# A change to a kernel

A Trainium2 kernel in Tile for eight cores. Each change is traced through the code before it is run; then its result is given, and at the end why.

## The inputs

From the reference program:

~~~python
kernel_name = 'mk_perceiver_d1_seqx_r4_b5f8c8'
~~~

The reference program's inputs, by name, type and shape, before any split over the cores:

~~~text
x: bfloat16 [64, 32, 256]
ctx_768: bfloat16 [64, 257, 192]
L0_xattn_Wq: bfloat16 [256, 256]
L0_xattn_bq: bfloat16 [256]
L0_xattn_Wk: bfloat16 [192, 256]
L0_xattn_bk: bfloat16 [256]
L0_xattn_Wv: bfloat16 [192, 256]
L0_xattn_bv: bfloat16 [256]
L0_xattn_Wo: bfloat16 [256, 256]
L0_xattn_bo: bfloat16 [256]
L0_attn_W: bfloat16 [256, 256]
L0_attn_proj: bfloat16 [256]
L0_attn_concat_w: bfloat16 [256, 512]
L0_attn_concat_b: bfloat16 [256]
L0_ffn_Wg: bfloat16 [8, 256]
L0_ffn_W1: bfloat16 [8, 1024, 256]
L0_ffn_b1: bfloat16 [8, 1024]
L0_ffn_Wo: bfloat16 [256, 512]
L0_ffn_bo: bfloat16 [256]
~~~

## The kernel

This version passes the check below.

~~~python
import ml_dtypes
import numpy as np
import concourse.bass as bass
import concourse.tile as tile
from concourse import mybir
F32 = mybir.dt.float32
BF = mybir.dt.bfloat16
U32 = mybir.dt.uint32
I32 = mybir.dt.int32
AF = mybir.ActivationFunctionType
OP = mybir.AluOpType
EN = mybir.EngineType
GROUPS = [list(range(8))]
NEG = -1e30
def input_shard_spec():
    ax = ("core_a", "core_b", "hbm")
    return {
        "x": (ax, None, None),
        "ctx_768": (ax, None, None),
        "L0_ffn_W1": (ax, None, None),
        "L0_ffn_b1": (ax, None),
        "L0_ffn_Wo": (ax, None),
        "L0_attn_concat_w": (ax, None),
    }
def _table():
    b = np.zeros((128, 408), np.float32)
    p = np.arange(128)
    def tt(i):
        return 8 * ((i // 8) % 8) + 2 * ((i % 8) // 2) + i // 64
    b[:, 0:128] = np.eye(128)
    b[:, 128:136] = np.where(p[:, None] // 16 == np.arange(8)[None, :], 0.25, 0.0)
    pn = ((p % 32) // 2) * 8 + (p // 32) * 2 + p % 2
    b[p, 136 + pn] = 1.0
    t, al = tt(p), p % 2
    b[:, 264:392] = np.where((t[None, :] < t[:, None]) & (al[None, :] == al[:, None]), 0.0, NEG)
    b[:, 392:396] = np.where((p[:, None] // 16) % 4 == np.arange(4)[None, :], 0.25, 0.0)
    b[:, 396:404] = np.arange(8)[None, :]
    b[:, 404] = -0.5
    b[:, 405] = 1.0
    return b.astype(ml_dtypes.bfloat16)
def kernel(tc, ins, outs):
    nc = tc.nc
    x, ctxd = ins["x"], ins["ctx_768"]
    out = outs[0]
    V, S, T, P, SY = nc.vector, nc.scalar, nc.tensor, nc.gpsimd, nc.sync
    btd = nc.inline_tensor(_table(), name="btab")
    with tc.sbuf_pool(name="sb", bufs=1) as sb, tc.sbuf_pool(name="wk", bufs=3) as wk, tc.psum_pool(name="ps", bufs=1) as pp:
        cnt = {"tp": 0, "mm": 0}
        def tp(i=None):
            if i is None:
                i = cnt["tp"] % 2
                cnt["tp"] += 1
            return pp.tile([128, 1024], BF, tag=f"tp{i}", name="tp")
        def mm(i=None):
            if i is None:
                i = cnt["mm"] % 2
                cnt["mm"] += 1
            return pp.tile([128, 512], F32, tag=f"mm{i}", name="mm")
        def big():
            return pp.tile([128, 2, 512], F32, tag="S", name="S", bufs=2)
        warm = sb.tile([1, 8], F32, name="warm")
        V.memset(warm[:], 0.0)
        S.activation(warm[:], warm[:], AF.Exp)
        xn = sb.tile([128, 2, 256], BF, name="xn")
        for h in range(2):
            SY.dma_start(out=xn[:, h], in_=x[:, :, :].rearrange("(b s) q c -> s b q c", s=2)[h])
        idb = sb.tile([128, 408], BF, name="idb")
        SY.dma_start(out=idb[:], in_=btd[:, :])
        ident = idb[:, 0:128]
        ind8 = idb[:, 128:136]
        perm = idb[:, 136:264]
        cmask = idb[:, 264:392]
        onec = idb[:, 405:406]
        rows = sb.tile([4, 128], BF, name="rows")
        rows2 = sb.tile([4, 128], BF, name="rows2")
        for i, (rt, nm) in enumerate([(rows, "L0_xattn_bq"), (rows, "L0_xattn_bk")]):
            P.dma_start(out=rt[2 * (i % 2):2 * (i % 2) + 2, :], in_=ins[nm][:].rearrange("(a b) -> a b", b=128))
        ctx = sb.tile([128, 8, 384], BF, name="ctx")
        def load_ctx(h):
            SY.dma_start(out=ctx[:, 4 * h:4 * h + 4],
                         in_=ctxd[:, 0:256, :].rearrange("(b s) (p k) c -> s p b (k c)", k=2, s=2)[h])
        wq = sb.tile([128, 2, 256], BF, name="wq")
        S.dma_start(out=wq[:], in_=ins["L0_xattn_Wq"][:, :].rearrange("(k p) n -> p k n", p=128))
        load_ctx(0)
        wkv1 = sb.tile([128, 2, 2, 256], BF, name="wkv1")
        wkv2 = sb.tile([128, 2, 256], BF, name="wkv2")
        def load_kv(i, nm):
            w = ins[nm][:, :]
            S.dma_start(out=wkv1[:, i], in_=bass.AP(w.tensor, w.offset, [[256, 128], [64 * 256, 2], [1, 256]]))
        load_kv(0, "L0_xattn_Wk")
        ctail = sb.tile([8, 192], BF, name="ctail")
        P.dma_start(out=ctail[:], in_=ctxd[:, 256, :])
        w1n = sb.tile([128, 2, 4, 256], BF, name="w1n")
        SY.dma_start(out=w1n[:], in_=ins["L0_ffn_W1"][0, :, :].rearrange("(a p h) d -> p a h d", a=2, h=4))
        load_kv(1, "L0_xattn_Wv")
        b1n = sb.tile([128, 2, 4], BF, name="b1n")
        P.dma_start(out=b1n[:], in_=ins["L0_ffn_b1"][0, :].rearrange("(a p h) -> p a h", a=2, h=4))
        wos = sb.tile([32, 512], BF, name="wos")
        S.dma_start(out=wos[:], in_=ins["L0_ffn_Wo"][:, :])
        cws = sb.tile([32, 512], BF, name="cws")
        S.dma_start(out=cws[:], in_=ins["L0_attn_concat_w"][:, :])
        load_ctx(1)
        for i, (rt, nm) in enumerate([(rows2, "L0_xattn_bv"), (rows2, "L0_attn_proj")]):
            P.dma_start(out=rt[2 * (i % 2):2 * (i % 2) + 2, :], in_=ins[nm][:].rearrange("(a b) -> a b", b=128))
        wg = sb.tile([8, 256], BF, name="wg")
        P.dma_start(out=wg[:], in_=ins["L0_ffn_Wg"][:, :])
        wox = sb.tile([128, 2, 256], BF, name="wox")
        SY.dma_start(out=wox[:], in_=ins["L0_xattn_Wo"][:, :].rearrange("(k p) n -> p k n", p=128))
        brow = sb.tile([128, 3, 256], BF, name="brow")
        wat = sb.tile([128, 2, 256], BF, name="wat")
        def load_brow(i, nm):
            SY.dma_start(out=brow[:, i], in_=ins[nm][:].rearrange("(o n) -> o n", o=1).to_broadcast([128, 256]))
        load_brow(0, "L0_xattn_bo")
        SY.dma_start(out=wat[:], in_=ins["L0_attn_W"][:, :].rearrange("(k p) n -> p k n", p=128))
        load_brow(1, "L0_ffn_bo")
        load_brow(2, "L0_attn_concat_b")
        ft = sb.tile([128, 13], F32, name="ft")
        iota8 = ft[:, 4:12]
        mhalf = ft[:, 12:13]
        def layernorm(src, dst, n):
            st = wk.tile([128, 2, 6], F32, name="st")
            mv = wk.tile([128, 2, 2], F32, name="mv")
            rs = wk.tile([128, 2, 1], F32, name="rs")
            for i in range(n):
                V.bn_stats(st[:, i], src[:, i])
                V.bn_aggr(mv[:, i], st[:, i])
            V.tensor_scalar(mv[:, 0:n, 1:2], mv[:, 0:n, 1:2], 1e-5, None, OP.add)
            P.tensor_tensor(rs[:, 0:n], mv[:, 0:n, 1:2], mhalf.unsqueeze(1).to_broadcast([128, n, 1]), OP.pow)
            for i in range(n):
                V.tensor_scalar(dst[:, i], src[:, i], mv[:, i, 0:1], rs[:, i, 0:1], OP.subtract, OP.mult)
        cols = sb.tile([128, 8], F32, name="cols")
        xl = sb.tile([128, 2, 256], BF, name="xl")
        xlT = sb.tile([128, 2, 256], BF, name="xlT")
        qT = sb.tile([128, 2, 256], BF, name="qT")
        qbd = sb.tile([128, 2, 4, 256], BF, name="qbd")
        def queries():
            V.tensor_copy(ft[:], idb[:, 392:405])
            layernorm(xn, xl, 2)
            t = tp()
            T.transpose(t[:, 0:4], rows[:, :], ident[0:4, 0:4])
            V.tensor_copy(cols[:, 0:4], t[:, 0:4])
            t1 = tp()
            for s in range(2):
                for k in range(2):
                    T.transpose(t1[:, k * 256 + s * 128:k * 256 + s * 128 + 128], xl[:, s, k * 128:k * 128 + 128], ident)
            V.tensor_copy(xlT[:].rearrange("p a b -> p (a b)"), t1[:, 0:512])
            for f in range(2):
                m = mm()
                for k in range(2):
                    T.matmul(m[:, 0:256], wq[:, k, f * 128:f * 128 + 128], xlT[:, k, :], start=(k == 0), stop=(k == 1))
                S.activation(qT[:, f], m[:, 0:256], AF.Identity, bias=cols[:, f:f + 1])
        def spread(i):
            V.tensor_copy(wkv2[0:64, i], wkv1[64:128, i, 1])
            V.tensor_copy(wkv2[64:128, i], wkv1[0:64, i, 0])
        def query_blocks():
            for h in range(4):
                V.tensor_scalar(qbd[:, :, h, :], qT[:], ft[:, h:h + 1], None, OP.mult)
        cT1 = sb.tile([128, 2, 8, 128], BF, name="cT1")
        cT2 = sb.tile([128, 8, 128], BF, name="cT2")
        kT = sb.tile([128, 2, 2, 8, 128], BF, name="kT")
        vv = sb.tile([128, 8, 2, 16, 17], BF, name="vv")
        P.memset(vv[:, :, :, :, 16:17], 1.0)
        pT = sb.tile([128, 8, 2, 2, 2, 4, 32], BF, name="pT")
        rall = sb.tile([128, 2, 256], BF, name="rall")
        ys = [sb.tile([128, 256], BF, name=f"ys{s}") for s in range(2)]
        den = sb.tile([128, 2, 16], F32, name="den")
        def keys(s):
            b0 = 4 * s
            t = tp()
            for k in range(2):
                for b in range(4):
                    T.transpose(t[:, k * 512 + b * 128:k * 512 + b * 128 + 128], ctx[:, b0 + b, k * 256:k * 256 + 128], ident)
            V.tensor_copy(cT1[:, :, b0:b0 + 4, :], t[:].rearrange("p (k b n) -> p k b n", k=2, b=4))
            t = tp()
            for b in range(4):
                T.transpose(t[:, b * 128:b * 128 + 128], ctx[:, b0 + b, 128:256], ident)
            V.tensor_copy(cT2[:, b0:b0 + 4, :], t[:, 0:512].rearrange("p (b n) -> p b n", b=4))
        def key_proj(s):
            b0 = 4 * s
            for f in range(2):
                ms = big()
                for k in range(2):
                    T.matmul(ms[:, k], wkv1[:, 0, k, f * 128:f * 128 + 128], cT1[:, k, b0:b0 + 4, :], start=True, stop=False)
                for k in range(2):
                    T.matmul(ms[:, k], wkv2[64 * k:64 * k + 64, 0, f * 128:f * 128 + 128], cT2[64 * k:64 * k + 64, b0:b0 + 4, :], start=False, stop=True)
                S.activation(kT[:, f, :, b0:b0 + 4, :], ms[:].rearrange("p k (b n) -> p k b n", b=4), AF.Identity, bias=cols[:, 2 + f:3 + f])
        def scores(b):
            sc = big()
            for k in range(2):
                for f in range(2):
                    for g in range(2):
                        T.matmul(sc[:, g, (2 * k + f) * 128:(2 * k + f) * 128 + 128],
                                 kT[64 * g:64 * g + 64, f, k, b, :],
                                 qbd[64 * g:64 * g + 64, f, :, b * 32:b * 32 + 32], start=True, stop=True)
            S.activation(pT[:, b].rearrange("p a b c d e -> p a (b c d e)"), sc[:], AF.Exp)
        def values(b):
            ms = [mm(), mm()]
            for k in range(2):
                for j in range(2):
                    T.matmul(ms[k][:, j * 256:j * 256 + 256], cT1[:, k, b + j, :], wkv1[:, 1, k, :], start=True, stop=False)
                    T.matmul(ms[k][:, j * 256:j * 256 + 256], cT2[64 * k:64 * k + 64, b + j, :], wkv2[64 * k:64 * k + 64, 1, :], start=False, stop=True)
            for k in range(2):
                V.tensor_copy(vv[:, b:b + 2, k, :, 0:16], ms[k][:].rearrange("p (b h d) -> p b h d", b=2, h=16))
        part = [[sb.tile([128, 16, 16], dt, name=f"{nm}{s}") for nm, dt in (("otl", F32), ("oo", BF))] for s in range(2)]
        def attend(s):
            b0 = 4 * s
            otl, oo = part[s]
            mt = mm()
            T.matmul(mt[:, 0:256], ct1[:, b0:b0 + 4, :], wkv1[:, 1, 0, :], start=True, stop=False)
            T.matmul(mt[:, 0:256], ct2[:, b0:b0 + 4, :], wkv2[0:64, 1, :], start=False, stop=True)
            V.tensor_tensor(otl[:], mt[:, 0:256].rearrange("p (h d) -> p h d", h=16), ptl[:, s].unsqueeze(2).to_broadcast([128, 16, 16]), OP.mult)
            mo = mm()
            for h in range(16):
                f, g, hh = h // 8, (h // 4) % 2, h % 4
                for k in range(2):
                    for b in range(4):
                        T.matmul(mo[32 * b:32 * b + 32, h * 17:h * 17 + 17], pT[:, b0 + b, g, k, f, hh, :], vv[:, b0 + b, k, h, :],
                                 start=(k == 0), stop=(k == 1), tile_position=(0, 32 * b))
            mo3 = mo[:, 0:272].rearrange("p (h d) -> p h d", h=16)
            V.tensor_tensor(den[:, s], mo3[:, :, 16], ptl[:, s], OP.add)
            rden = wk.tile([128, 16], F32, name="rden")
            V.reciprocal(rden[:], den[:, s])
            V.tensor_tensor(otl[:], otl[:], mo3[:, :, 0:16], OP.add)
            V.tensor_tensor(oo[:], otl[:], rden[:].unsqueeze(2).to_broadcast([128, 16, 16]), OP.mult)
        def project(s):
            otl, oo = part[s]
            t = tp()
            for f in range(2):
                T.transpose(t[:, f * 128:f * 128 + 128], oo[:, 8 * f:8 * f + 8, :], ident)
            oT = wk.tile([128, 2, 16, 4, 2], BF, name="oT")
            for f in range(2):
                V.tensor_scalar(oT[:, f], t[:, f * 128:f * 128 + 128].rearrange("p (b s a) -> p s b a", b=4, a=2), cols[:, 4 + f:5 + f], None, OP.add)
            my = mm()
            for f in range(2):
                T.matmul(my[:, 0:256], oT[:, f], wox[:, f, :], start=(f == 0), stop=False)
            T.matmul(my[:, 0:256], perm, xn[:, s], start=False, stop=True)
            V.tensor_tensor(ys[s][:], my[:, 0:256], brow[:, 0, :], OP.add)
        pack = sb.tile([128, 2304], BF, name="pack")
        w1m = sb.tile([128, 2, 4, 256], BF, name="w1m")
        wall = sb.tile([128, 8, 2304], BF, name="wall")
        def w1_shift():
            for a in range(2):
                for h in range(4):
                    V.tensor_scalar(w1m[:, a, h], w1n[:, a, h], w1n[:, a, h, 255:256], None, OP.subtract)
            V.tensor_copy(w1m[:, :, :, 255], b1n[:])
        def w1_flip(k):
            t = tp()
            for a in range(2):
                for h in range(4):
                    T.transpose(t[:, a * 512 + h * 128:a * 512 + h * 128 + 128], w1m[:, a, h, k * 128:k * 128 + 128], ident)
            V.tensor_copy(pack[:, k * 1024:k * 1024 + 1024], t[:])
        def small_flip():
            t = tp()
            for c in range(4):
                T.transpose(t[:, c * 32:c * 32 + 32], cws[:, c * 128:c * 128 + 128], ident[0:32, 0:32])
            for h in range(4):
                T.transpose(t[:, 128 + h * 32:160 + h * 32], wos[:].rearrange("d (p h) -> d h p", h=4)[:, h, :], ident[0:32, 0:32])
            V.tensor_copy(pack[:, 2048:2304], t[:, 0:256])
        def send_weights():
            with tc.collective(replica_groups=GROUPS, shared_outs=[wall[:]], sems=1, stream="w") as cc:
                cc.remote_dma_broadcast_einops(wall[:], pack[:], remote_sem=cc.sems[0], repeat="R p f -> S p R f")
                cc.wait_inc(cc.sems[0], 16, acquire=[wall[:]])
        ct1 = sb.tile([128, 8, 32], BF, name="ct1")
        ct2 = sb.tile([64, 8, 32], BF, name="ct2")
        ktl = sb.tile([128, 2, 8], BF, name="ktl")
        prod = sb.tile([128, 2, 8, 32], BF, name="prod")
        ptl = sb.tile([128, 2, 16], F32, name="ptl")
        def tail_keys():
            t2 = tp()
            T.transpose(t2[:, 0:8], ctail[:, 0:128], ident[0:8, 0:8])
            T.transpose(t2[0:64, 8:16], ctail[:, 128:192], ident[0:8, 0:8])
            for dst, src in ((ct1[:], t2[:, 0:8]), (ct2[:], t2[0:64, 8:16])):
                n = dst.shape[0]
                V.tensor_copy(dst.rearrange("p (s b) q -> p s b q", s=2),
                              src.rearrange("p (b s) -> p s b", s=2).unsqueeze(3).to_broadcast([n, 2, 4, 32]))
            m = mm()
            for f in range(2):
                T.matmul(m[:, f * 8:f * 8 + 8], wkv1[:, 0, 0, f * 128:f * 128 + 128], ct1[:, :, 0], start=True, stop=False)
                T.matmul(m[:, f * 8:f * 8 + 8], wkv2[0:64, 0, f * 128:f * 128 + 128], ct2[:, :, 0], start=False, stop=True)
            for f in range(2):
                V.tensor_scalar(ktl[:, f], m[:, f * 8:f * 8 + 8], cols[:, 2 + f:3 + f], None, OP.add)
            for f in range(2):
                V.tensor_tensor(prod[:, f], qT[:, f].rearrange("p (b q) -> p b q", q=32),
                                ktl[:, f].unsqueeze(2).to_broadcast([128, 8, 32]), OP.mult)
        def tail_scores():
            m = mm()
            for s in range(2):
                for f in range(2):
                    T.matmul(m[:, s * 16 + f * 8:s * 16 + f * 8 + 8], prod[:, f, 4 * s:4 * s + 4, :], ind8, start=True, stop=True)
            S.activation(ptl[:].rearrange("p s h -> p (s h)"), m[:, 0:32], AF.Exp)
        prep = sb.tile([128, 2, 128], BF, name="prep")
        wgm = sb.tile([8, 256], BF, name="wgm")
        wgT = sb.tile([128, 2, 8], BF, name="wgT")
        def small_prep():
            V.tensor_scalar(wgm[:], wg[:], wg[:, 255:256], None, OP.subtract)
            V.memset(wgm[:, 255:256], 0.0)
            t = tp()
            T.transpose(t[:, 16:20], rows2[:, :], ident[0:4, 0:4])
            for k in range(2):
                T.transpose(t[:, k * 8:k * 8 + 8], wgm[:, k * 128:k * 128 + 128], ident[0:8, 0:8])
            V.tensor_copy(cols[:, 4:8], t[:, 16:20])
            V.tensor_copy(wgT[:].rearrange("p a b -> p (a b)"), t[:, 0:16])
            V.tensor_copy(prep[:], cols[:, 6:8].unsqueeze(2).to_broadcast([128, 2, 128]))
        with tc.manual_schedule(engines={EN.PE, EN.DVE, EN.Activation, EN.Pool}):
            queries()
            keys(0)
            spread(0)
            query_blocks()
            key_proj(0)
            tail_keys()
            scores(0)
            w1_shift()
            tail_scores()
            w1_flip(0)
            scores(1)
            w1_flip(1)
            small_flip()
            send_weights()
            spread(1)
            scores(2)
            values(0)
            scores(3)
            keys(1)
            key_proj(1)
            values(2)
            small_prep()
            scores(4)
            attend(0)
            scores(5)
            values(4)
            scores(6)
            project(0)
            scores(7)
            values(6)
            attend(1)
            project(1)
        okf = wk.tile([128, 32], F32, name="okf")
        oks = wk.tile([128, 32], F32, name="oks")
        okc = wk.tile([128, 1], F32, name="okc")
        okb = wk.tile([128, 1], BF, name="okb")
        den2 = den[:].rearrange("p s h -> p (s h)")
        V.tensor_scalar(okf[:], den2, 1e-20, None, OP.is_ge)
        V.scalar_tensor_tensor(oks[:], den2, 1e30, okf[:], OP.is_le, OP.mult, accum_out=okc[:])
        V.tensor_copy(okb[:], okc[:])
        m = mm()
        T.matmul(m[0:1, 0:1], okb[:], onec, start=True, stop=True)
        oki = sb.tile([1, 1], I32, name="oki")
        V.tensor_copy(oki[:], m[0:1, 0:1])
        good = nc.values_load(oki[0:1, 0:1], min_val=0, max_val=4096)
        with tc.If(good < 4096):
            for b in range(8):
                s, bl = b // 4, b % 4
                for f in range(2):
                    for g in range(2):
                        r = slice(64 * g, 64 * g + 64)
                        qc = wk.tile([128, 4, 32], BF, name="qc")
                        V.tensor_copy(qc[r], qbd[r, f, :, b * 32:b * 32 + 32])
                        sc = big()
                        for k in range(2):
                            T.matmul(sc[:, 0, k * 128:k * 128 + 128], qc[r].rearrange("p a b -> p (a b)"), kT[r, f, k, b, :], start=True, stop=True)
                        T.matmul(sc[:, 0, 256:257], qc[r].rearrange("p a b -> p (a b)"), ktl[r, f, b:b + 1], start=True, stop=True)
                        sl = wk.tile([128, 257], F32, name="sl")
                        V.tensor_scalar(sl[:], sc[:, 0, 0:257], 10000.0, -10000.0, OP.min, OP.max)
                        nm = wk.tile([128, 1], F32, name="nmx")
                        V.tensor_reduce(nm[:], sl[:], mybir.AxisListType.X, OP.max, negate=True)
                        pe = wk.tile([128, 257], BF, name="pe")
                        S.activation(pe[:], sl[:], AF.Exp, bias=nm[:])
                        t = tp()
                        for k in range(2):
                            T.transpose(t[:, k * 128:k * 128 + 128], pe[:, k * 128:k * 128 + 128], ident)
                            V.tensor_copy(pT[:, b, g, k, f].rearrange("p a b -> p (a b)"), t[:, k * 128:k * 128 + 128])
                        for hh in range(4):
                            h = f * 8 + g * 4 + hh
                            V.tensor_copy(ptl[32 * bl:32 * bl + 32, s, h:h + 1], pe[32 * hh:32 * hh + 32, 256:257])
            for s in range(2):
                attend(s)
                project(s)
        for s in range(2):
            with tc.collective(replica_groups=GROUPS, shared_outs=[rall[64 * s:64 * s + 64]], sems=1) as cc:
                cc.remote_dma_broadcast_einops(rall[64 * s:64 * s + 64], ys[s][:], remote_sem=cc.sems[0],
                                               rearrange="R (S t q) c -> S (R q) t c", sizes={"t": 2})
                cc.wait_inc(cc.sems[0], 16, acquire=[rall[64 * s:64 * s + 64]])
        xf, xfT, x3, x3b, comb, gls = [], [], [], [], [], []
        def over_time(s):
            xa = sb.tile([128, 1, 256], BF, name=f"xa{s}")
            layernorm(rall[:, s:s + 1], xa, 1)
            t = tp(s)
            for k in range(2):
                T.transpose(t[:, k * 128:k * 128 + 128], xa[:, 0, k * 128:k * 128 + 128], ident)
            xaT = sb.tile([128, 2, 128], BF, name=f"xaT{s}")
            V.tensor_copy(xaT[:].rearrange("p a b -> p (a b)"), t[:, 0:256])
            m = mm(s)
            for f in range(2):
                for k in range(2):
                    T.matmul(m[:, f * 128:f * 128 + 128], wat[:, k, f * 128:f * 128 + 128], xaT[:, k, :], start=(k == 0), stop=(k == 1))
            hp = sb.tile([128, 2, 128], BF, name=f"hp{s}")
            S.activation(hp[:].rearrange("p a b -> p (a b)"), m[:, 0:256], AF.Tanh)
            m = mm(s)
            for k in range(2):
                T.matmul(m[:, 0:128], prep[:, k, :], hp[:, k, :], start=(k == 0), stop=(k == 1))
            lg = sb.tile([128, 128], F32, name=f"lg{s}")
            V.tensor_tensor(lg[:], m[:, 0:128], cmask, OP.add)
            mx = sb.tile([128, 1], F32, name=f"mx{s}")
            V.tensor_reduce(mx[:], lg[:], mybir.AxisListType.X, OP.max, negate=True)
            at = sb.tile([128, 128], BF, name=f"at{s}")
            rsum = sb.tile([128, 1], F32, name=f"rsum{s}")
            S.activation(at[:], lg[:], AF.Exp, bias=mx[:], accum_out=rsum[:])
            V.reciprocal(rsum[:], rsum[:])
            an = sb.tile([128, 128], BF, name=f"an{s}")
            V.tensor_scalar(an[:], at[:], rsum[:], None, OP.mult)
            t = tp(s)
            T.transpose(t[:, 0:128], an[:], ident)
            aT = sb.tile([128, 128], BF, name=f"aT{s}")
            V.tensor_copy(aT[:], t[:, 0:128])
            m = mm(s)
            for k in range(2):
                T.matmul(m[:, k * 128:k * 128 + 128], xa[:, 0, k * 128:k * 128 + 128], aT[:], start=True, stop=True)
            cxT = sb.tile([128, 2, 128], BF, name=f"cxT{s}")
            V.tensor_copy(cxT[:].rearrange("p a b -> p (a b)"), m[:, 0:256])
            m = mm(s)
            for c in range(4):
                src = xaT if c < 2 else cxT
                T.matmul(m[:, 0:256], src[:, c % 2, :], wall[:, :, 2048 + c * 32:2080 + c * 32],
                         start=(c == 0), stop=(c == 3))
            x3_ = sb.tile([128, 1, 256], F32, name=f"x3{s}")
            V.tensor_tensor(x3_[:, 0], m[:, 0:256], brow[:, 2, :], OP.add)
            ot = sb.tile([128, 256], F32, name=f"ot{s}")
            S.activation(ot[:], x3_[:, 0], AF.Tanh)
            for h in range(2):
                V.tensor_copy(ot[64 * h:64 * h + 2], xa[64 * h:64 * h + 2, 0])
            V.tensor_tensor(x3_[:, 0], ot[:], rall[:, s], OP.add)
            xf_ = sb.tile([128, 1, 256], BF, name=f"xf{s}")
            layernorm(x3_, xf_, 1)
            x3b_ = sb.tile([128, 256], F32, name=f"x3b{s}")
            P.tensor_tensor(x3b_[:], x3_[:, 0], brow[:, 1, :], OP.add)
            V.memset(xf_[:, :, 255:256], 1.0)
            t = tp(s)
            for k in range(2):
                T.transpose(t[:, k * 128:k * 128 + 128], xf_[:, 0, k * 128:k * 128 + 128], ident)
            xfT_ = sb.tile([128, 2, 128], BF, name=f"xfT{s}")
            V.tensor_copy(xfT_[:].rearrange("p a b -> p (a b)"), t[:, 0:256])
            m = mm(s)
            for k in range(2):
                T.matmul(m[:, 0:8], xfT_[:, k, :], wgT[:, k, :], start=(k == 0), stop=(k == 1))
            gl = sb.tile([128, 8], F32, name=f"gl{s}")
            V.tensor_copy(gl[:], m[:, 0:8])
            m8 = wk.tile([128, 8], F32, name="m8")
            i8 = wk.tile([128, 8], U32, name="i8")
            V.max(m8[:], gl[:])
            V.max_index(i8[:], m8[:], gl[:])
            i2 = wk.tile([128, 2], F32, name="i2")
            V.tensor_copy(i2[:], i8[:, 0:2])
            nm = wk.tile([128, 1], F32, name="nm")
            V.tensor_scalar(nm[:], m8[:, 0:1], -1.0, None, OP.mult)
            ge = wk.tile([128, 8], F32, name="ge")
            zz = wk.tile([128, 1], F32, name="zz")
            S.activation(ge[:], gl[:], AF.Exp, bias=nm[:], accum_out=zz[:])
            sel = wk.tile([128, 8], F32, name="sel")
            V.tensor_scalar(sel[:], iota8, i2[:, 0:1], None, OP.is_equal)
            V.scalar_tensor_tensor(sel[:], iota8, i2[:, 1:2], sel[:], OP.is_equal, OP.add)
            s12 = wk.tile([128, 1], F32, name="s12")
            V.tensor_tensor(sel[:], sel[:], ge[:], OP.mult)
            V.tensor_reduce(s12[:], sel[:], mybir.AxisListType.X, OP.add)
            V.scalar_tensor_tensor(s12[:], zz[:], 1e-9, s12[:], OP.mult, OP.add)
            V.reciprocal(s12[:], s12[:])
            cb = sb.tile([128, 8], F32, name=f"comb{s}")
            V.tensor_scalar(cb[:], sel[:], s12[:], None, OP.mult)
            return xfT_, x3b_, cb
        chain = [over_time(0), over_time(1)]
        for s in range(2):
            xfT_, x3b_, cb = chain[s]
            acc = None
            for e in range(8):
                ab = big()
                for h in (1, 0):
                    for k in range(2):
                        T.matmul(ab[:, h], xfT_[:, k, :], wall[:, e, k * 1024 + h * 512:k * 1024 + h * 512 + 512],
                                 start=(k == 0), stop=(k == 1))
                sg = wk.tile([128, 512], BF, name="sg")
                S.activation(sg[:], ab[:, 1], AF.Sigmoid)
                gg = wk.tile([128, 512], BF, name="gg")
                V.scalar_tensor_tensor(gg[:], ab[:, 0], cb[:, e:e + 1], sg[:], OP.mult, OP.mult)
                if acc is None:
                    acc = gg
                else:
                    nacc = wk.tile([128, 512], BF, name="acc")
                    V.tensor_tensor(nacc[:], acc[:], gg[:], OP.add)
                    acc = nacc
            t = tp(s)
            for h in range(4):
                T.transpose(t[:, h * 128:h * 128 + 128], acc[:, h * 128:h * 128 + 128], ident)
            gT = wk.tile([128, 4, 128], BF, name="gT")
            V.tensor_copy(gT[:].rearrange("p a b -> p (a b)"), t[:, 0:512])
            m = mm(s)
            for h in range(4):
                T.matmul(m[:, 0:256], gT[:, h], wall[:, :, 2176 + h * 32:2208 + h * 32], start=(h == 0), stop=(h == 3))
            yo = wk.tile([128, 256], BF, name="yo")
            V.tensor_tensor(yo[:], m[:, 0:256], x3b_[:], OP.add)
            gat = sb.tile([128, 8, 256], BF, name=f"gat{s}")
            with tc.collective(replica_groups=GROUPS, shared_outs=[gat[:]], sems=1) as cc:
                cc.remote_dma_broadcast_einops(gat[:], yo[:], remote_sem=cc.sems[0], repeat="R p f -> S p R f")
                cc.wait_inc(cc.sems[0], 16, acquire=[gat[:]])
            for hs in range(2):
                for al in range(2):
                    eng = SY if al == 0 else S
                    dst = out[:, :, :].rearrange("(t u) (j v a) c -> u v a t j c", u=2, v=2, a=2)[hs, s, al]
                    eng.dma_start(out=dst, in_=gat[64 * hs + al:64 * hs + 64:2])
~~~

## The check

Each version is built for the chip and then run in the instruction-level simulator with its race detector on. The run must end, and the outputs must be finite and agree with the reference within bounds. A version can fail by a data race, a semaphore race, a deadlock, NaN or inf, wrong values, a read of memory that it has not written, or a refusal by the build. The simulator fills memory that was never written with NaN and refuses most reads of bytes that still belong to an earlier tile. Tile gives a tile its slot at its first write; tiles of one tag take their slots in the order in which the code first writes them, while other ready work may be reordered; a deadlock over slots is found when the kernel is built. The race detector takes semaphore waits and drains, with what follows from them, as order. Queue order serves between TensorE's matmuls and transposes, except in the row-tile case below; on another engine it does not order a compute instruction's write after an earlier compute instruction's read, whatever the distance. It also counts as data races, when nothing orders them, two engines on one PSUM bank and 32-partition quadrant, reads included; two matmuls from different row tiles of one tiling mode into one bank and quadrant; and two Pool instructions in which different Q7 cores both read or both write the same 16 partitions, the cores being counted from each operand's start partition. A wait on an engine's compute instruction covers its earlier compute instructions. Most reads of SBUF or PSUM bytes last written under another tensor's name are refused, padding included.

## Change 1, to the kernel above

~~~diff
--- before.py
+++ after.py
@@ -55,9 +55,20 @@
             if i is None:
                 i = cnt["mm"] % 2
                 cnt["mm"] += 1
-            return pp.tile([128, 512], F32, tag=f"mm{i}", name="mm")
+            return pp.tile([128, 384], F32, tag=f"mm{i}", name="mm")
         def big():
             return pp.tile([128, 2, 512], F32, tag="S", name="S", bufs=2)
+        zf = sb.tile([128, 512], BF, name="zf")
+        V.memset(zf[:], 0.0)
+        def keep_busy(n, cols=128):
+            if cols > 128:
+                t = big()
+                for _ in range(n):
+                    T.matmul(t[:, 0, 0:cols], zf[:, 0:128], zf[:, 0:cols], start=True, stop=True)
+                return
+            t = pp.tile([128, 128], F32, tag=f"fill{cnt['mm'] % 2}", name="fill")
+            for _ in range(n):
+                T.matmul(t[:, 0:cols], zf[:, 0:128], zf[:, 0:cols], start=True, stop=True)
         warm = sb.tile([1, 8], F32, name="warm")
         V.memset(warm[:], 0.0)
         S.activation(warm[:], warm[:], AF.Exp)
@@ -100,10 +111,11 @@
         cws = sb.tile([32, 512], BF, name="cws")
         S.dma_start(out=cws[:], in_=ins["L0_attn_concat_w"][:, :])
         load_ctx(1)
-        for i, (rt, nm) in enumerate([(rows2, "L0_xattn_bv"), (rows2, "L0_attn_proj")]):
-            P.dma_start(out=rt[2 * (i % 2):2 * (i % 2) + 2, :], in_=ins[nm][:].rearrange("(a b) -> a b", b=128))
         wg = sb.tile([8, 256], BF, name="wg")
-        P.dma_start(out=wg[:], in_=ins["L0_ffn_Wg"][:, :])
+        def late_loads():
+            for i, (rt, nm) in enumerate([(rows2, "L0_xattn_bv"), (rows2, "L0_attn_proj")]):
+                P.dma_start(out=rt[2 * (i % 2):2 * (i % 2) + 2, :], in_=ins[nm][:].rearrange("(a b) -> a b", b=128))
+            P.dma_start(out=wg[:], in_=ins["L0_ffn_Wg"][:, :])
         wox = sb.tile([128, 2, 256], BF, name="wox")
         SY.dma_start(out=wox[:], in_=ins["L0_xattn_Wo"][:, :].rearrange("(k p) n -> p k n", p=128))
         brow = sb.tile([128, 3, 256], BF, name="brow")
@@ -116,7 +128,8 @@
         load_brow(2, "L0_attn_concat_b")
         ft = sb.tile([128, 13], F32, name="ft")
         iota8 = ft[:, 4:12]
-        mhalf = ft[:, 12:13]
+        mhalf = sb.tile([128, 1], F32, name="mhalf")
+        V.memset(mhalf[:], -0.5)
         def layernorm(src, dst, n):
             st = wk.tile([128, 2, 6], F32, name="st")
             mv = wk.tile([128, 2, 2], F32, name="mv")
@@ -125,7 +138,7 @@
                 V.bn_stats(st[:, i], src[:, i])
                 V.bn_aggr(mv[:, i], st[:, i])
             V.tensor_scalar(mv[:, 0:n, 1:2], mv[:, 0:n, 1:2], 1e-5, None, OP.add)
-            P.tensor_tensor(rs[:, 0:n], mv[:, 0:n, 1:2], mhalf.unsqueeze(1).to_broadcast([128, n, 1]), OP.pow)
+            P.tensor_tensor(rs[:, 0:n], mv[:, 0:n, 1:2], mhalf[:].unsqueeze(1).to_broadcast([128, n, 1]), OP.pow)
             for i in range(n):
                 V.tensor_scalar(dst[:, i], src[:, i], mv[:, i, 0:1], rs[:, i, 0:1], OP.subtract, OP.mult)
         cols = sb.tile([128, 8], F32, name="cols")
@@ -133,17 +146,18 @@
         xlT = sb.tile([128, 2, 256], BF, name="xlT")
         qT = sb.tile([128, 2, 256], BF, name="qT")
         qbd = sb.tile([128, 2, 4, 256], BF, name="qbd")
-        def queries():
+        def query_norm():
+            layernorm(xn, xl, 2)
             V.tensor_copy(ft[:], idb[:, 392:405])
-            layernorm(xn, xl, 2)
-            t = tp()
-            T.transpose(t[:, 0:4], rows[:, :], ident[0:4, 0:4])
-            V.tensor_copy(cols[:, 0:4], t[:, 0:4])
-            t1 = tp()
+        def query_flip():
+            t = tp()
             for s in range(2):
                 for k in range(2):
-                    T.transpose(t1[:, k * 256 + s * 128:k * 256 + s * 128 + 128], xl[:, s, k * 128:k * 128 + 128], ident)
-            V.tensor_copy(xlT[:].rearrange("p a b -> p (a b)"), t1[:, 0:512])
+                    T.transpose(t[:, k * 256 + s * 128:k * 256 + s * 128 + 128], xl[:, s, k * 128:k * 128 + 128], ident)
+            T.transpose(t[:, 512:516], rows[:, :], ident[0:4, 0:4])
+            V.tensor_copy(xlT[:].rearrange("p a b -> p (a b)"), t[:, 0:512])
+            V.tensor_copy(cols[:, 0:4], t[:, 512:516])
+        def query_proj():
             for f in range(2):
                 m = mm()
                 for k in range(2):
@@ -159,7 +173,6 @@
         cT2 = sb.tile([128, 8, 128], BF, name="cT2")
         kT = sb.tile([128, 2, 2, 8, 128], BF, name="kT")
         vv = sb.tile([128, 8, 2, 16, 17], BF, name="vv")
-        P.memset(vv[:, :, :, :, 16:17], 1.0)
         pT = sb.tile([128, 8, 2, 2, 2, 4, 32], BF, name="pT")
         rall = sb.tile([128, 2, 256], BF, name="rall")
         ys = [sb.tile([128, 256], BF, name=f"ys{s}") for s in range(2)]
@@ -174,7 +187,7 @@
             t = tp()
             for b in range(4):
                 T.transpose(t[:, b * 128:b * 128 + 128], ctx[:, b0 + b, 128:256], ident)
-            V.tensor_copy(cT2[:, b0:b0 + 4, :], t[:, 0:512].rearrange("p (b n) -> p b n", b=4))
+            S.activation(cT2[:, b0:b0 + 4, :], t[:, 0:512].rearrange("p (b n) -> p b n", b=4), AF.Copy)
         def key_proj(s):
             b0 = 4 * s
             for f in range(2):
@@ -194,13 +207,14 @@
                                  qbd[64 * g:64 * g + 64, f, :, b * 32:b * 32 + 32], start=True, stop=True)
             S.activation(pT[:, b].rearrange("p a b c d e -> p a (b c d e)"), sc[:], AF.Exp)
         def values(b):
-            ms = [mm(), mm()]
-            for k in range(2):
-                for j in range(2):
-                    T.matmul(ms[k][:, j * 256:j * 256 + 256], cT1[:, k, b + j, :], wkv1[:, 1, k, :], start=True, stop=False)
-                    T.matmul(ms[k][:, j * 256:j * 256 + 256], cT2[64 * k:64 * k + 64, b + j, :], wkv2[64 * k:64 * k + 64, 1, :], start=False, stop=True)
-            for k in range(2):
-                V.tensor_copy(vv[:, b:b + 2, k, :, 0:16], ms[k][:].rearrange("p (b h d) -> p b h d", b=2, h=16))
+            ms = big()
+            for j in range(2):
+                for k in range(2):
+                    T.matmul(ms[:, k, j * 256:j * 256 + 256], cT1[:, k, b + j, :], wkv1[:, 1, k, :], start=True, stop=False)
+                for k in range(2):
+                    T.matmul(ms[:, k, j * 256:j * 256 + 256], cT2[64 * k:64 * k + 64, b + j, :], wkv2[64 * k:64 * k + 64, 1, :], start=False, stop=True)
+            for k in range(2):
+                V.tensor_copy(vv[:, b:b + 2, k, :, 0:16], ms[:, k].rearrange("p (b h d) -> p b h d", b=2, h=16))
         part = [[sb.tile([128, 16, 16], dt, name=f"{nm}{s}") for nm, dt in (("otl", F32), ("oo", BF))] for s in range(2)]
         def attend(s):
             b0 = 4 * s
@@ -248,7 +262,10 @@
             for a in range(2):
                 for h in range(4):
                     T.transpose(t[:, a * 512 + h * 128:a * 512 + h * 128 + 128], w1m[:, a, h, k * 128:k * 128 + 128], ident)
-            V.tensor_copy(pack[:, k * 1024:k * 1024 + 1024], t[:])
+            if k:
+                S.activation(pack[:, k * 1024:k * 1024 + 1024], t[:], AF.Copy)
+            else:
+                V.tensor_copy(pack[:, k * 1024:k * 1024 + 1024], t[:])
         def small_flip():
             t = tp()
             for c in range(4):
@@ -302,16 +319,20 @@
             V.tensor_copy(wgT[:].rearrange("p a b -> p (a b)"), t[:, 0:16])
             V.tensor_copy(prep[:], cols[:, 6:8].unsqueeze(2).to_broadcast([128, 2, 128]))
         with tc.manual_schedule(engines={EN.PE, EN.DVE, EN.Activation, EN.Pool}):
-            queries()
+            keep_busy(12, 512)
+            query_norm()
+            late_loads()
+            P.memset(vv[:, :, :, :, 16:17], 1.0)
+            query_flip()
             keys(0)
+            query_proj()
             spread(0)
             query_blocks()
             key_proj(0)
+            w1_shift()
+            scores(0)
+            w1_flip(0)
             tail_keys()
-            scores(0)
-            w1_shift()
-            tail_scores()
-            w1_flip(0)
             scores(1)
             w1_flip(1)
             small_flip()
@@ -319,17 +340,18 @@
             spread(1)
             scores(2)
             values(0)
+            tail_scores()
             scores(3)
             keys(1)
+            values(2)
             key_proj(1)
-            values(2)
-            small_prep()
             scores(4)
             attend(0)
             scores(5)
             values(4)
+            project(0)
             scores(6)
-            project(0)
+            small_prep()
             scores(7)
             values(6)
             attend(1)
~~~

### Trace

1. The hunks, in order.
 - `mm` tiles shrink from 512 to 384 fp32 columns (tags mm0, mm1). New `zf` [128,512] BF and `keep_busy`, which uses tag S or tag fill.
 - The loads of `rows2` and `wg` move into `late_loads`.
 - `mhalf` becomes its own tile with a memset of -0.5, and the `layernorm` operand becomes `mhalf[:]`.
 - `queries` splits into `query_norm`, `query_flip` and `query_proj`; the `rows` transpose goes to `t[:, 512:516]`.
 - The memset of the ones column of `vv` moves into the schedule.
 - The `cT2` copy and the k=1 copy in `w1_flip` go to the Scalar engine.
 - `values` uses one `big()` tile.
 - The schedule list is reordered: `tail_keys`, `tail_scores`, `values(2)`, `project(0)` and `small_prep` all move.

2. Does an `mm` user exceed 384 columns? `query_proj` uses 256, `tail_keys` 16, `tail_scores` 32, `attend` 256 and 272, `project` 256, and `over_time` at most 256. The 512-column user was `values`, which now takes `big()`. In the final expert loop `m` uses 256. None exceeds 384.

3. PSUM banks: tp0 and tp1 take 2048 bytes each, one bank apiece; mm0 and mm1 are padded to one bank each; S takes two slots of two banks. That is 2 + 2 + 4 = 8. A `fill` tag would be a ninth bank, but the only call is `keep_busy(12, 512)`, for which `cols > 128` returns early. No `fill` tile is ever created.

4. `keep_busy`: 12 matmuls with K=128 write `t[:, 0, 0:512]`, exactly one 2 KiB bank, each with start=True. `zf` is fully written by `V.memset(zf[:], 0.0)` beforehand. All are TensorE instructions with the same row tile, so queue order serves. Nobody reads `t`; the slot is released after its last writer, and the later S tiles follow in code order.

5. Pool side: `late_loads` issues three DMAs and then the `vv` memset. `rows2` and `wg` are first read in `small_prep`, later in the code, so the dependence is tracked. Column 16 of `vv` is written before `attend(0)`; `values` writes 0:16. `mhalf` is memset in full before `layernorm` reads it, and both inputs of the pow start at partition 0.

6. `query_norm` and `query_flip`: `ft` is copied after the layernorm, which no longer needs it; its readers are `query_blocks` and later `iota8`. The `tp` tile has 1024 BF columns; 0:512 holds the four transposes and 512:516 the bias rows, all one 2 KiB bank. `cols[:, 0:4]` is written before `query_proj` reads `cols[:, f:f + 1]`. That closes for columns 0 to 3 only.

7. The Scalar copies read BF PSUM into BF SBUF (`cT2`, `pack`). The Trainium skill's PSUM page lets ScalarE read any dtype at a multiple of its element size. Legal, and Tile orders them against TensorE.

8. `values` on `big()`: for j=0, K=128 matmuls start bank 0 and bank 1 in columns 0:256; then K=64 matmuls add with row tiles 0 and 64, into bank 0 for k=0 and bank 1 for k=1. Do two row tiles meet in one bank? They do not: k picks the bank. For j=1 the start clears the bank's written-bits only after the j=0 group in that bank is finished, and columns 256:512 are disjoint. The copies read `ms[:, k]`, 512 columns, all written.

9. Reordered schedule, data first. `tail_keys` runs before `tail_scores`, which writes `ptl` before `attend(0)` reads it. `values(2)` needs `cT1` and `cT2` for b=2,3, written by `keys(0)`, and `wkv2[:, 1]` from `spread(1)`. `attend(0)` needs `scores(0..3)` and `values(0)`, `values(2)`; all are earlier. `key_proj(1)` follows `keys(1)`, and `scores(4)` follows that. `values(4)` uses `keys(1)`. These close.

10. Next is `project(0)`, which now stands after `values(4)`, while `small_prep` stands after `scores(6)`. The read is `V.tensor_scalar(oT[:, f], ..., cols[:, 4 + f:5 + f], None, OP.add)`: for f=0 column 4, for f=1 column 5. Who writes columns 4 and 5 before it? `query_flip` writes `cols[:, 0:4]`. The only other writer is `V.tensor_copy(cols[:, 4:8], t[:, 16:20])` in `small_prep`. Formerly `small_prep` came before `attend(0)` and so before `project(0)`; now it comes after.

11. Could the scheduler still run the write first? The read is earlier in program order, so the later write to the same bytes is a write-after-read that Tile keeps behind it, and DVE is under `manual_schedule`. Every order therefore leaves columns 4 and 5 unwritten at that read. `cols` is a bufs=1 tile, placed at the write of columns 0:4, so the slot exists but those bytes (16 to 23 in each partition) were never written.

12. What follows if the read is let through: whatever those bytes hold enters `oT` for half s=0, then `my`, then `ys[0]`, then the broadcast `rall`. The fallback under `tc.If(good < 4096)` tests only `den`, which never touches `cols[:, 4:6]`, so it does not rerun the half. `project(1)` comes after `small_prep` and reads written values.

13. Weighing: the space, bank, engine and race checks close. The certain fault, on every schedule, is the read in `project(0)` of `cols[:, 4:6]` before `small_prep` writes them. It is met first as a read of never-written memory. The forecast is a failure by unwritten read.

Verdict before the run: it reads memory that it has not written, or goes out of bounds (chance of passing: 3 in 100).

### Result

The version read memory that it had not written, or went out of bounds.

~~~text
concourse.bass_interp.WorkerFailure: Worker process crashed during simulation: 1 (exit code 1), 2 (exit code 1), 3 (exit code 1), 4 (exit code 1), 5 (exit code 1), 6 (exit code 1), 7 (exit code 1), 8 (exit code 1)
Worker 1 raised RuntimeError: Attempt to read data for sbuf tensor cols_148 (id: 27) accessed memory that's uninitialized
(The other workers' errors are in this exception's `raised`, and on stderr.)
~~~

## Trying a fix

Steps 10 and 11 found this fault. The message's `cols` is the tensor whose columns 4 and 5 `project(0)` reads before `small_prep()` writes them. The repair must supply that write first; moving `small_prep()` directly ahead keeps the new early place of `project(0)`.

~~~diff
--- before.py
+++ after.py
@@ -350,7 +350,7 @@
             scores(5)
             values(4)
+            small_prep()
             project(0)
             scores(6)
-            small_prep()
             scores(7)
             values(6)
~~~

`small_prep()` writes `cols[:, 4:8]` from `rows2`, whose loads stand in `late_loads()`, so both halves of `project` find their bias. Its one `tp` tile still alternates with that of `project(0)`, and each is evacuated at once, so no slot deadlock arises. PSUM stays at eight banks. The remaining risk is a second fault behind the first, in `values` on `big()` or the Scalar copies; their bank and order checks close, so a pass is likely. Chance of passing: 90 in 100.

The patched version passed the check.

The run confirms that with `small_prep()` ahead of `project(0)` the read of `cols` is served and no second fault shows in the check; the patched version was not run on a chip. The patch cures the fault. It gives up the late place of `small_prep()` after `scores(6)`. Moving `project(0)` behind that call would also put the write first, at the cost of its early place; no run tested that.

## Why change 1 failed

The rule that decides the case is that a read must follow a write of its bytes; it comes from the check and the message. Before the change, `small_prep()` stood ahead of `scores(4)`, and so ahead of `attend(0)` and `project(0)`, which protected the bias read. A chip would be harmed by the code's own order: the bias of the first half would be whatever SBUF held, added into `oT`, carried by the `wox` matmuls into `ys[0]` and sent from there in slices to the cores (not run).

The trace in hindsight. Steps 10 and 11 decided it: they list the two writers of `cols`, place `small_prep` after `project(0)`, and shut out a reordering that would save the read. The result confirms the tensor and the kind of fault.

The bank count of 8 in step 3 and the closings in steps 5 and 8 agree with the patched version, which keeps those lines and passes.

To carry over. When a schedule list is reordered or a helper is moved later, list for each tile that the moved helpers read or write which helper writes each range of it, and check that every reader of that range still comes after it.
